# A change to a kernel

A Trainium2 kernel in Tile. Each change is traced through the code before it is run; then its result is given, and at the end why.

## The inputs

From the reference program:

~~~python
kernel_name = 'mk_pixart_seq_d1_seqx_r4_5fe24f'
~~~

The reference program's inputs, by name, type and shape:

~~~text
x: float32 [16, 256, 256]
cond_1024: float32 [16, 256]
ctx_1024: float32 [16, 256, 256]
L0_xcond_W_mod: float32 [256, 1536]
L0_xcond_b_mod: float32 [1536]
L0_xcond_W_qkv: float32 [256, 768]
L0_xcond_b_qkv: float32 [768]
L0_xcond_W_proj: float32 [256, 256]
L0_xcond_b_proj: float32 [256]
L0_xcond_W_qc: float32 [256, 256]
L0_xcond_b_qc: float32 [256]
L0_xcond_W_kvc: float32 [256, 512]
L0_xcond_b_kvc: float32 [512]
L0_xcond_W_cproj: float32 [256, 256]
L0_xcond_b_cproj: float32 [256]
L0_xcond_W_mlp1: float32 [256, 1024]
L0_xcond_b_mlp1: float32 [1024]
L0_xcond_W_mlp2: float32 [1024, 256]
L0_xcond_b_mlp2: float32 [256]
~~~

## The kernel

This version passes the check below. Parts that the changes do not touch are left out, as marked.

~~~python
from collections import defaultdict
from itertools import islice, zip_longest
from contextlib import ExitStack
import concourse.bass as bass
import concourse.tile as tile
from concourse import mybir
from concourse.masks import make_identity
from concourse._compat import with_exitstack
F32 = mybir.dt.float32
F32R = mybir.dt.float32r
AF = mybir.ActivationFunctionType
ALU = mybir.AluOpType
AX = mybir.AxisListType
P = 128
EPS = 1e-6
@with_exitstack
def pixart_block(
    ctx: ExitStack,
    tc: tile.TileContext,
    x, cond, ctxt,
    W_mod, b_mod, W_qkv, W_proj, b_proj, W_qc, W_kvc,
    W_cproj, b_cproj, W_mlp1, W_mlp2, b_mlp2, bias_rows,
    out,
):
    nc = tc.nc
    B, N, H = x.shape
    NH = 16
    HD = H // NH
    SCALE = HD ** -0.5
    NT = N // P
    KC = H // P
    MLP = W_mlp1.shape[1]
    NF = MLP // P
    class InOrder:
        def __init__(self, eng, on):
            self.eng, self.on = eng, on
        def __getattr__(self, op):
            f = getattr(self.eng, op)
            def issue(*a, **k):
                i = f(*a, **k)
                return tc.keep_in_program_order(i) if self.on else i
            return issue
    E_ = {'M': ((-17, -12, -10, -1, 1), (0, 3, 4, 7, 9), (8, 11, 13, 15)), 'CUT': 8, 'LN': {'s': 'pool', 'c': 'pool', 'q': 'pool'}, 'ON': (1, 1, 1), 'L0': -16, 'L1': 1, 'S0': -7, 'A0': 0, 'T0': 1, 'H': (7, 11, 14, 15), 'S1': 5, 'A1': 7, 'L2': 9, 'T1': 9, 'S2': 32, 'AP': 23, 'DV': (0, 1), 'HP': (1, 0), 'BZ': {}, 'AV': {1: [(1, 2), (1, 3)], 9: [(0, 0), (0, 1)]}, 'AHEAD': (0, 0, 0, 0, 0, 2), 'W1P': [(-9, 1), (-8, 1), (-7, 1), (-6, 1), (-5, 1), (-5, 5), (-4, 1), (-4, 3), (-4, 5), (-3, 1), (-3, 3), (-3, 5), (-2, 1)], 'W2P': [(-4, 7), (-3, 0), (-3, 4), (-3, 6), (-3, 7), (-2, 2), (-2, 4), (-2, 6), (-1, 0), (-1, 1)], 'XP': 1, 'IL': 1, 'MF': 0, 'SH': 4, 'RAMP': 1, 'HA': 1, 'MP': 16, 'W': (7, 1, 0, 0), 'PRE': 'z0qp z0kp load rest ld2 one0 silu b12 brow L0a turn L0b b4 L0d scale T0t sc1 hik lok L1a T0h L1b T0l b4 shift hiq K0a L1d bk loq K0m K0h K0x0 K0x1 K0y0p K0y1p T1t K0l T1h K0l0 K0l1 bq T1l Q0a Q0m Q0h Q0x0 Q0y0p Q0x1 Q0y1p Q0l Q0l0 Q0l1 z1kp z1qp K1a K1b hiv lov Q1a Q1b K1x0 K1x1 K1y0 K1y1 K1l K1l0 K1l1 Q1x0 Q1x1 Q1y0 Q1y1 Q1l Q1l0 Q1l1 L2a L2b L2c V0a V0b bv b5 ld3', 'SL': {(-1, 0): 'V1a', (-1, 1): 'T2t T2h T2p vone z2kp z2qp', (-1, 2): 'V1b', (-1, 3): 'rest', (-1,4): 'M0 rest one1 ld4', (-1, 5): 'K2a L3a', (-1, 6): 'K2m L3b L3p L3c', (-1, 7): 'd3 one2 rest', (0, 0): 'd6 rest', (0, 1): 'rest', (0, 2): 'd3', (0, 4): 'rest', (1, 0): 'rest', (1, 2): 'rest', (1, 4): 'rest', (30, 0): 'd3', (30, 1): 'd2', (30, 2): 'd3', (30, 5): 'd3', (31, 1): 'd2'}}
    PE = InOrder(nc.tensor, True)
    ACT, DVE, POOL, SP = (InOrder(e, True) for e in (nc.scalar, nc.vector, nc.gpsimd, nc.sync))
    const = ctx.enter_context(tc.tile_pool(name="const", bufs=1))
    work = ctx.enter_context(tc.tile_pool(name="work", bufs=2))
    dram = ctx.enter_context(tc.tile_pool(name="dram", bufs=2, space=bass.MemoryType.DRAM))
    psum = ctx.enter_context(tc.tile_pool(name="psum", bufs=2, space=bass.MemoryType.PSUM))
    LONG, SHORT = "gen", "tr"
    ps_turn = [0]
    def ps_gen(name, tag=None):
        if tag is None and ps_turn[0] is not None:
            ps_turn[0] ^= 1
            tag = (SHORT, LONG)[ps_turn[0]]
        tag = tag or SHORT
        return psum.tile([P, 512], F32, tag=tag, name=name, bufs=2)
    wz = const.tile([P, P], F32, name="wz")
    DVE.memset(wz, 0.0)
    ident = const.tile([P, P], F32, name="ident")
    make_identity(nc, ident)
    mhalf = const.tile([P, 2], F32, name="mhalf")
    POOL.memset(mhalf, -0.5)
    big = [const.tile([P, 2, 8, N], F32R, name=f"big{i}") for i in range(3)]
    vts = [const.tile([P, NT, NH, 32], F32, name=f"v{i}") for i in range(3)]
    wself = const.tile([P, 16, H], F32R, name="wself")
    ones = const.tile([8, N], F32, name="ones")
    DVE.memset(ones, 1.0)
    BMOD, BQKV, BQC, BKVC, BM1 = 0, 12, 18, 20, 24
    ct_ = work.tile([B, 2, H], F32, tag="qkh", name="c_sb", bufs=3)
    c_sb, th = ct_[:, 0], ct_[:, 1]
    SP.dma_start(c_sb, cond)
    X = {}
    def tok(ap, b):
        return ap[b].rearrange("(t p) h -> p t h", p=P)
    def load_x(b):
        X[b] = work.tile([P, NT, H], F32, tag="x", name=f"x_{b}", bufs=5)
        SP.dma_start(X[b], tok(x, b))
    brow = const.tile([32, P], F32, name="brow")
    def stage(w_ap, c0, name, tag="pt", bufs=5, t=None, q=SP):
        if t is None:
            t = work.tile([P, KC, H], F32, tag=tag, name=name, bufs=bufs)
        q.dma_start(t, w_ap[:, c0:c0 + H].rearrange("(k p) c -> p k c", p=P))
        return t
    def split(hi, lo, src, eng=POOL, hp=0):
        (DVE, POOL, ACT)[E_['HP'][hp]].tensor_copy(hi, src) if E_['HP'][hp] < 2 else ACT.copy(hi, src)
        eng.tensor_tensor(lo, src, hi, ALU.subtract)
    def wtile(name, c):
        return [const.tile([P, KC, c], F32R, name=f"{name}{s}") for s in ("h", "l")]
# ... lines 90 to 92 left out
    cpT = const.tile([P, 12, B], F32, name="cpT")
    bqkv = const.tile([P, 6, B], F32, name="bqkv")
    sc1 = const.tile([P, 2, 2, B], F32, name="sc1")
    bT = const.tile([P, 32], F32, name="bT")
    sT = const.tile([P, KC, B], F32, name="sT")
    cb = const.tile([P, H], F32, name="cb")
    gd = dram.tile([B, 4, H], F32, name="gd", bufs=1)
    cd = dram.tile([1, H], F32, name="cd", bufs=1)
    st = psum.tile([P, 2, 512], F32, tag="st", name="st", bufs=1)
    sp = psum.tile([P, 2, 512], F32, tag="s", name="s", bufs=1)
    spots = []
    def cols(dst, src, rhs, bias, name):
        pst = st[:, len(spots) % 2, 2 * B * len(spots):]
        spots.append(name)
        n = 0
        for w in src:
            for t in range(w.shape[2] // P):
                for k in range(KC):
                    PE.matmul(pst[:, n * B:(n + 1) * B], w[:, k, t * P:(t + 1) * P], rhs[:, k],
                              start=(k == 0), stop=(k == KC - 1))
                n += 1
        DVE.tensor_tensor(dst, pst[:, :n * B].rearrange("p (n b) -> p n b", b=B),
                          bias.unsqueeze(2).to_broadcast([P, n, B]), ALU.add)
    def cols_wide(dst, w, lhs, bias, name):
        row = work.tile([B, H], F32, tag="xg", name=f"row_{name}")
        pst = ps_gen(f"ps_{name}")
        for k in range(KC):
            PE.matmul(pst[:B, :H], lhs[:, k], w[:, k], start=(k == 0), stop=(k == KC - 1))
        ACT.copy(row, pst[:B, :H])
        yield
        pst = ps_gen(f"psc_{name}")
        for n in range(KC):
            PE.transpose(pst[:, n * B:(n + 1) * B], row[:, n * P:(n + 1) * P], ident[:B, :B])
        DVE.tensor_tensor(dst, pst[:, :KC * B].rearrange("p (n b) -> p n b", b=B),
                          bias.unsqueeze(2).to_broadcast([P, KC, B]), ALU.add)
    def busy(n, where):
        for _ in range(n):
            PE.matmul(where[:, :P], wz, wz, start=True, stop=True)
    ts = [work.tile([P, 2, KC, H], F32, tag="pt", name=f"wf{i}", bufs=5) for i in range(3)]
    wm0, wm1, wk, wq, wv = (ts[i // 2][:, i % 2] for i in range(5))
    dummy = const.tile([P, 2], F32, name="dummy")
    def f_load():
        X[0] = work.tile([P, NT, H], F32, tag="x", name="x_0", bufs=5)
        ACT.dma_start(X[0], tok(x, 0))
        stage(W_mod, H, "", t=wm1)
        SP.dma_start(brow, bias_rows)
        stage(W_qkv, H, "", t=wk)
        stage(W_mod, 0, "", t=wm0)
        stage(W_qkv, 0, "", t=wq)
        load_x(1)
        stage(W_qkv, 2 * H, "", t=wv)
    def f_silu():
        ACT.activation(dummy, mhalf, AF.Tanh)
        ACT.activation(th, c_sb, AF.Tanh, scale=0.5)
        DVE.scalar_tensor_tensor(th, th, 1.0, c_sb, ALU.add, ALU.mult)
    def f_turn():
        pst = st[:, 1, 480:]
        for k in range(KC):
            PE.transpose(pst[:, k * B:(k + 1) * B], th[:, k * P:(k + 1) * P], ident[:B, :B])
        ACT.mul(sT.rearrange("p k b -> p (k b)"), pst[:, :KC * B], 0.5)
    def f_brow():
        pst = sp[:, 1, :32]
        PE.transpose(pst[:, :32], brow, ident[:32, :32])
        ACT.copy(bT, pst[:, :32])
    def f_scale():
        cols(cpT[:, 2:4], [wm1], sT, bT[:, BMOD + 2:BMOD + 4], "scale")
    def f_sc1():
        DVE.tensor_scalar(sc1[:, 0], cpT[:, 2:4], 1.0, None, ALU.add)
    def f_shift():
        cols(cpT[:, 0:2], [wm0], sT, bT[:, BMOD:BMOD + 2], "shift")
    def f_b(i):
        w = (wq, wk, wv)[i]
        cols(bqkv[:, 2 * i:2 * i + 2], [w], cpT, bT[:, BQKV + 2 * i:BQKV + 2 * i + 2], "b" + "qkv"[i])
    def f_hi(i):
        ACT.copy((Wq, Wk, Wv)[i][0], (wq, wk, wv)[i])
    def f_lo(i):
        w = (Wq, Wk, Wv)[i]
        (POOL if i < 2 else DVE).tensor_tensor(w[1], (wq, wk, wv)[i], w[0], ALU.subtract)
    def setup_rest():
        gb = work.tile([B, 2, 2, H], F32, tag="pt", name="gb", bufs=5)
        gA, bb = gb[:, 0], gb[:, 1]
        bc = const.tile([1, H], F32, name="bc")
# ... lines 175 to 180 left out
        pst = ps_gen("ps_ga")
# ... lines 182 to 185 left out
        pst = ps_gen("ps_pb")
# ... lines 187 to 192 left out
        pst = ps_gen("ps_cb")
# ... lines 194 to 213 left out
    def layernorm(src, name):
        o = Box()
        def stats():
            o.st = work.tile([P, NT, 6], F32, tag="bnst", name=f"st_{name}")
            for t in range(NT):
                DVE.bn_stats(o.st[:, t], src()[:, t])
        def rstd(power=True):
            o.mv = work.tile([P, NT, 2], F32, tag="bnmv", name=f"mv_{name}")
            for t in range(NT):
                DVE.bn_aggr(o.mv[:, t], o.st[:, t])
            o.rs = work.tile([P, NT], F32, tag="rstd", name=f"rs_{name}")
            DVE.tensor_scalar(o.rs, o.mv[:, :, 1], EPS, None, ALU.add)
            if power:
                o.pow()
        def pow():
            POOL.tensor_tensor(o.rs, o.rs, mhalf, ALU.pow)
        def apply(eng=E_['LN'].get(name[0])):
            o.xn = work.tile([P, NT, H], F32, tag="xn", name=f"xn_{name}", bufs=3)
            if eng == "act":
                nb = work.tile([P, NT], F32, tag="nb", name=f"nb_{name}")
                DVE.scalar_tensor_tensor(nb, o.mv[:, :, 0], -1.0, o.rs, ALU.mult, ALU.mult)
            for t in range(NT):
                if eng == "act":
                    ACT.activation(o.xn[:, t], src()[:, t], AF.Identity, bias=nb[:, t:t + 1],
                                   scale=o.rs[:, t:t + 1])
                else:
                    (DVE if eng == "dve" else POOL).tensor_scalar(
                        o.xn[:, t], src()[:, t], o.mv[:, t, 0:1], o.rs[:, t:t + 1],
                        ALU.subtract, ALU.mult)
        o.steps, o.pow = [stats, rstd, apply], pow
        return o
    def transposed(src, name, scale=None, pool=False):
        o = Box()
        def turn():
            o.ps = ps_gen(f"psT_{name}", SHORT)
            for f in range(KC):
                for t in range(NT):
                    PE.transpose(o.ps[:, f * N + t * P:f * N + (t + 1) * P],
                                 src()[:, t, f * P:(f + 1) * P], ident)
        def high():
            hi = work.tile([P, KC, N], F32R, tag="xTh", name=f"xTh_{name}", bufs=5)
            lo = work.tile([P, KC, N], F32R, tag="xTl", name=f"xTl_{name}", bufs=5)
            o.xT = (hi, lo)
            if scale is None:
                ACT.copy(hi.rearrange("p k n -> p (k n)"), o.ps)
            else:
                for f in range(KC):
                    ACT.activation(hi[:, f], o.ps[:, f * N:(f + 1) * N], AF.Identity, scale=scale[f])
        def low():
            hi, lo = o.xT
            if scale is None:
                DVE.tensor_tensor(lo.rearrange("p k n -> p (k n)"), o.ps,
                                  hi.rearrange("p k n -> p (k n)"), ALU.subtract)
            else:
                for f in range(KC):
                    DVE.scalar_tensor_tensor(lo[:, f], o.ps[:, f * N:(f + 1) * N], scale[f],
                                             hi[:, f], ALU.mult, ALU.subtract)
        def low_pool():
            hi, lo = o.xT
            y = work.tile([P, KC, N], F32, tag="y", name=f"y_{name}", bufs=2)
            if scale is None:
                ACT.copy(y.rearrange("p k n -> p (k n)"), o.ps)
            else:
                for f in range(KC):
                    ACT.activation(y[:, f], o.ps[:, f * N:(f + 1) * N], AF.Identity, scale=scale[f])
            POOL.tensor_tensor(lo, y, hi, ALU.subtract)
        o.parts = [turn, high, low]
        o.low_pool = low_pool
        o.turn, o.high, o.low = turn, high, low_pool if pool else low
        return o
    def mm3(dst, W, f, xT):
        n = 0
        for k in range(KC):
            for a, b in ((W[0], xT[0]), (W[0], xT[1]), (W[1], xT[0])):
                PE.matmul(dst, a[:, k, f * P:(f + 1) * P], b[:, k],
                          start=(n == 0), stop=(n == 3 * KC - 1))
                n += 1
    def mm3_tok(dst, xT, t, W, kn=KC, start=True, stop=True):
        n = 0
        for k in range(kn):
            for a, b in ((xT[0], W[0]), (xT[0], W[1]), (xT[1], W[0])):
                PE.matmul(dst, a[:, k, t * P:(t + 1) * P], b[:, k],
                          start=(start and n == 0), stop=(stop and n == 3 * kn - 1))
                n += 1
    def lane(o, half):
        rows = slice(half * 64, half * 64 + 64)
        for low in (False, True):
            for f in range(2):
                for k in range(KC):
                    for a, b in (((1, 0),) if low else ((0, 0), (0, 1))):
                        xT, W = o.src.xT, o.W
                        x_, w_ = xT[a][rows, k], W[b][rows, k]
                        if o.tok:
                            x_ = x_[:, f * P:(f + 1) * P]
                        else:
                            w_ = w_[:, f * P:(f + 1) * P]
                        PE.matmul(o.ps[:, f * N:(f + 1) * N], *((x_, w_) if o.tok else (w_, x_)),
                                  start=o.fresh, stop=(half == 1 and low and k == KC - 1),
                                  skip_group_check=True)
                        o.fresh = False
                        yield
    def lanes(x, y):
        if x:
            x.ps, x.fresh = ps_gen(f"ps_{x.name}", LONG), True
        return zip_longest(*(lane(o, half) for half, o in enumerate((x, y)) if o))
    def run(steps, n=12):
        for _ in islice(steps, n):
            pass
    def to_stack(W, src, bias, dst, which, name):
        o = Box()
        lo_row = (2, 1)[which]
        o.W, o.src, o.tok, o.name = W, src, False, name
        def first():
            o.ps = ps_gen(f"ps_{name}", LONG)
            mm3(o.ps[:, 0:N], W, 0, src.xT)
        def third():
            mm3(o.ps[:, N:], W, 1, src.xT)
        def second():
            third()
            high()
        def high():
            o.hi = work.tile([P, KC, N], F32R, tag="qkh", name=f"h_{name}", bufs=3)
            for f in range(KC):
                ACT.activation(o.hi[:, f], o.ps[:, f * N:(f + 1) * N], AF.Identity, bias=bias[f])
        def low():
            o.lo = work.tile([P, KC, N], F32R, tag="qkl", name=f"l_{name}", bufs=3)
            for f in range(KC):
                DVE.scalar_tensor_tensor(o.lo[:, f], o.ps[:, f * N:(f + 1) * N], bias[f], o.hi[:, f],
                                         ALU.add, ALU.subtract)
        def low_pool():
            o.lo = work.tile([P, KC, N], F32R, tag="qkl", name=f"l_{name}", bufs=3)
            y = work.tile([P, KC, N], F32, tag="A", name=f"y_{name}", bufs=1)
            for f in range(KC):
                ACT.activation(y[:, f], o.ps[:, f * N:(f + 1) * N], AF.Identity, bias=bias[f])
            POOL.tensor_tensor(o.lo, y, o.hi, ALU.subtract)
        def send(f, part, q=SP):
            row = f * 64 + ((0, 3 - lo_row)[part] if part < 2 else lo_row)
            q.dma_start(dst[row:row + 4 * HD - 3:4].bitcast(F32), (o.hi if part < 2 else o.lo)[:, f].bitcast(F32))
        def send_all():
            for part in range(3):
                for f in range(KC):
                    send(f, part)
        o.send = send
        o.parts = [first, second, low]
        o.third = third
        o.low_pool = low_pool
        o.high, o.low = high, low
        o.send_high = lambda: [send(f, part) for part in range(2) for f in range(KC)]
        o.send_low = lambda: [send(f, 2) for f in range(KC)]
        o.steps = [first, second, lambda: (low(), send_all())]
        return o
    def to_v(W, src, vt, name):
        o = Box()
        o.W, o.src, o.tok, o.name = W, src, True, f"v_{name}"
        def first():
            o.ps = ps_gen(f"psv_{name}", SHORT)
            mm3_tok(o.ps[:, 0:H], src.xT, 0, W)
        def second():
            mm3_tok(o.ps[:, H:], src.xT, 1, W)
            keep()
        def keep():
            ACT.copy(vt[:, :, :, 0:HD], o.ps.rearrange("p (t h i) -> p t h i", t=NT, h=NH))
        o.steps = [first, second]
        o.keep = keep
        return o
    X1 = {}
    G = {}
    X2d = dram.tile([B, N, H], F32, name="x2d", bufs=1)
    def load(u):
        if u.kind == "s":
            load_x(u.b)
        else:
            u.ct = work.tile([P, NT, H], F32, tag="c", name=f"c_{u.b}")
            SP.dma_start(u.ct, tok(ctxt, u.b))
    def bc_t(ap):
        return ap.unsqueeze(1).to_broadcast([P, NT, H])
    def build_pre(u):
        b = u.b
        u.mx = None
        if u.kind == "s":
            ln = layernorm(lambda: X[b], f"s{b}")
            u.ln = [ln]
            T = transposed(lambda: ln.xn, f"s{b}", [sc1[:, 0, f, b:b + 1] for f in range(KC)])
            u.T = [T]
            u.K = to_stack(Wk, T, [bqkv[:, 2 + f, b:b + 1] for f in range(KC)], u.k, 1, f"k{b}")
            u.Q = to_stack(Wq, T, [bqkv[:, f, b:b + 1] for f in range(KC)], u.q, 0, f"q{b}")
            u.V = to_v(Wv, T, u.v, f"s{b}")
        else:
            lc = layernorm(lambda: u.ct, f"c{b}")
            lx = layernorm(lambda: X1[b], f"q{b}")
            u.ln = [lc, lx]
            Tc = transposed(lambda: lc.xn, f"c{b}", pool=True)
            Tx = transposed(lambda: lx.xn, f"q{b}", pool=True)
            u.T = [Tc, Tx]
            u.K = to_stack(Wkc, Tc, [bT[:, BKVC + f:BKVC + f + 1] for f in range(KC)], u.k, 1, f"kc{b}")
            u.Q = to_stack(Wqc, Tx, [bT[:, BQC + f:BQC + f + 1] for f in range(KC)], u.q, 0, f"qc{b}")
            u.V = to_v(Wvc, Tc, u.v, f"c{b}")
    def build_post(u):
        b, name = u.b, f"{u.kind}{u.b}"
        W = Wp if u.kind == "s" else Wcp
        o = Box()
        def begin():
            if u.kind == "c":
                return
            G[b] = work.tile([P, 2, H], F32, tag="g", name=f"g_{b}", bufs=3)
            SP.dma_start(G[b].rearrange("p a h -> p (a h)"),
                         gd[b, 0:2].rearrange("a h -> (a h)").partition_broadcast(P))
        def gate():
            if u.kind == "c":
                return
            o.xg = work.tile([P, NT, H], F32, tag="xg", name=f"xg_{b}")
            POOL.tensor_tensor(o.xg, X[b], bc_t(G[b][:, 1]), ALU.add)
        def turn(hf):
            o.ps = ps_gen(f"psA{hf}_{name}", SHORT)
            for t in range(NT):
                for r in range(2):
                    PE.transpose(o.ps[:, (2 * t + r) * P:(2 * t + r + 1) * P],
                                 u.oT[hf][:, r, t * P:(t + 1) * P], ident)
        def norm(hf):
            if hf == 0:
                o.A = work.tile([P, NT, H], F32, tag="A", name=f"A_{name}", bufs=1)
            pv = o.ps.rearrange("p (x h c) -> p x h c", x=4, h=4)
            rc = work.tile([P, 4, 4, 1], F32, tag="rc", name=f"rc{hf}_{name}")
            DVE.reciprocal(rc, pv[:, :, :, HD:HD + 1])
            A = o.A.rearrange("p t (r f) -> p (t r) f", r=2)[:, :, 64 * hf:64 * hf + 64]
            DVE.tensor_tensor(A.rearrange("p x (h i) -> p x h i", h=4),
                              pv[:, :, :, 0:HD], rc.to_broadcast([P, 4, 4, HD]), ALU.mult)
        aT = transposed(lambda: o.A, f"a{name}", pool=True)
        def proj(half):
            if half == 0:
                o.ps = ps_gen(f"psP_{name}")
            for t in range(NT):
                for k in range(KC):
                    for a, b in (((1, 0),) if half else ((0, 0), (0, 1))):
                        PE.matmul(o.ps[:, t * H:(t + 1) * H], aT.xT[a][:, k, t * P:(t + 1) * P], W[b][:, k],
                                  start=(half == t == k == b == 0), stop=(half == 1 and t == NT - 1 and k == KC - 1),
                                  skip_group_check=True)
        def end():
            t1 = work.tile([P, NT, H], F32, tag="t1", name=f"t1_{name}")
            o.t1 = t1
            ACT.copy(t1.rearrange("p t h -> p (t h)"), o.ps)
        def add():
            t1 = o.t1
            if u.kind == "s":
                POOL.tensor_tensor(t1, t1, bc_t(G[b][:, 0]), ALU.mult)
                X1[b] = work.tile([P, NT, H], F32, tag="x1", name=f"x1_{b}", bufs=5)
                POOL.tensor_tensor(X1[b], o.xg, t1, ALU.add)
            else:
                POOL.tensor_tensor(t1, t1, X1[b], ALU.add)
                o.out = t1
        def store():
            if u.kind == "c":
                SP.dma_start(tok(X2d, b), o.out)
        o.W, o.src, o.tok, o.name = W, aT, True, f"P_{name}"
        o.aT, o.begin, o.gate, o.turn, o.norm, o.proj, o.end, o.add, o.store = aT, begin, gate, turn, norm, proj, end, add, store
        u.post = o
        o.hurry = u.kind == "s" and b in (0, B - 1)
    def heads(g):
        return [(par, 2 * g + j) for j in range(2) for par in range(2)]
    turn_of_s = [0]
    def s_tile(u, g, par, t, bank=None, home=sp):
        alone = bank is None
        if alone:
            turn_of_s[0] ^= 1
            bank = turn_of_s[0]
        apart = isinstance(home, tuple)
        for j in range(2):
            PE.matmul((home[bank] if apart else home[:, bank])[:, j * N:(j + 1) * N],
                      u.q[par * 64:par * 64 + 63, 2 * g + j, t * P:(t + 1) * P],
                      u.k[par * 64:par * 64 + 63, 2 * g + j, :], start=True, stop=True)
            if j == 0:
                yield
        if u.mx is None:
            u.mx = work.tile([P, 2, 2, 4, NT], F32, tag="mx", name=f"mx_{u.n}", bufs=3)
        mx = u.mx.rearrange("p f r a t -> p r f a t")
        a = slice(2 * (g % 2), 2 * (g % 2) + 2)
        if alone or apart:
            src = home[bank] if apart else sp[:, bank]
            DVE.tensor_reduce(mx[:, par, g // 2, a, t], src.rearrange("p (j n) -> p j n", j=2),
                              AX.X, ALU.max)
        elif bank == 1:
            DVE.tensor_reduce(mx[:, :, g // 2, a, t], home.rearrange("p r (j n) -> p r j n", j=2),
                              AX.X, ALU.max)
        yield
    def m_part(u, hf):
        pst = ps_gen(f"psm_{u.n}_{hf}", SHORT)
        PE.transpose(pst[:16, :P], u.mx[:, hf].rearrange("p r a t -> p (r a t)"), ident)
        m = work.tile([16, P], F32R, tag="m", name=f"m_{u.n}_{hf}", bufs=1)
        ACT.mul(m, pst[:16, :P], -1.0)
        for par in range(2):
            SP.dma_start(u.q[par * 64 + 63:par * 64 + 64, 4 * hf:4 * hf + 4, :].bitcast(F32),
                         m[par * 8:(par + 1) * 8].bitcast(F32))
    def t_part(u, pair, par, st):
        for c in range(NT):
            PE.matmul(st[:, par, c * N:(c + 1) * N],
                      u.k[par * 64:par * 64 + 64, pair, c * P:(c + 1) * P],
                      u.q[par * 64:par * 64 + 64, pair, :], start=True, stop=True)
            if c == 0:
                yield
        yield
    def exp(u, pair, st):
        u.pt[pair] = work.tile([P, 2, NT, N], F32, tag="pt", name=f"pt_{u.n}_{pair}", bufs=5)
        ACT.activation(u.pt[pair].rearrange("p r c n -> p (r c n)"), st.rearrange("p r n -> p (r n)"),
                       AF.Exp, scale=SCALE)
    later = []
    def exps():
        for f in later:
            f()
        later.clear()
    def in_turn(*pieces):
        for _ in range(2):
            for f in pieces:
                next(f)
    def av_part(u, g):
        if g % 2 == 0:
            u.po = ps_gen(f"o_{u.n}_{g}", SHORT).rearrange("p (g n) -> p g n", g=2)
        for c in range(NT):
            for h in range(4):
                par, pair = g % 2, g // 2 * 4 + h
                PE.matmul(u.po[h * 32:(h + 1) * 32, g % 2], u.v[:, c, par * 8 + pair], u.pt[pair][:, par, c],
                          start=(c == 0), stop=(c == NT - 1), tile_position=(0, h * 32))
        if g % 2 == 1:
            oT = work.tile([P, 2, N], F32, tag="oT", name=f"oT_{u.n}_{g}")
            last = u.n == nu - 1 and g == 3
            (DVE.tensor_copy if last else ACT.copy)(oT.rearrange("p g n -> p (g n)"),
                                                    u.po.rearrange("p g n -> p (g n)"))
            u.oT.append(oT)
# ... lines 541 to 546 left out
    for n, (kind, b) in enumerate(seq):
        u = Box()
        u.n, u.kind, u.b = n, kind, b
        u.qk, u.v = big[n % 3], vts[n % 3]
        u.q, u.k = u.qk[:, 0], u.qk[:, 1]
        u.oT, u.pt = [], {}
        units.append(u)
    nu = len(units)
    M = {}
    def mlp_load(b):
        m = M[b] = Box()
        m.h, m.hT = {}, {}
        m.xt = work.tile([P, NT, H], F32, tag="x", name=f"x2_{b}", bufs=5)
        SP.dma_start(m.xt, tok(X2d, b))
        m.ln = layernorm(lambda: m.xt, f"m{b}")
    def mlp_bias(b):
        POOL.tensor_tensor(M[b].xt, M[b].xt, bc_t(cb), ALU.add)
    def mlp_stats(b):
        M[b].ln.steps[0]()
        M[b].ln.steps[1]()
    def mlp_apply(b):
        M[b].ln.steps[2]("dve")
    def mlp_residual(b):
        m = M[b]
        m.g = work.tile([P, 2, H], F32, tag="g", name=f"gm_{b}", bufs=3)
        SP.dma_start(m.g.rearrange("p a h -> p (a h)"),
                     gd[b, 2:4].rearrange("a h -> (a h)").partition_broadcast(P))
        m.xg = work.tile([P, NT, H], F32, tag="xg", name=f"xmg_{b}")
        DVE.tensor_tensor(m.xg, m.xt, bc_t(m.g[:, 1]), ALU.add)
    def mlp_T(b):
        m = M[b]
        pst = ps_gen(f"psT_m{b}", SHORT)
# ... lines 579 to 582 left out
        y = work.tile([P, KC, N], F32, tag="y", name=f"xTf_m{b}", bufs=2)
        hi, lo = (Wkc, Wqc)[b % 2]
# ... lines 585 to 594 left out
        m.xT = (hi, lo)
    NCH = NF // 2
    def mlp_first(b, c, park=None):
        ph = ps_gen(f"ph_{b}_{c}", LONG).rearrange("p (j n) -> p j n", j=2)
        for j in range(2):
            mm3(ph[:, j], W1, 2 * c + j, M[b].xT)
        if park is not None:
            kept = work.tile([P, 2, N], F32, tag=park[0], name=f"hk_{b}_{c}", bufs=park[1])
            for j in range(2):
                f = BM1 + 2 * c + j
                DVE.tensor_scalar(kept[:, j], ph[:, j], bT[:, f:f + 1], None, ALU.add)
            ph = kept
        M[b].h[c] = ph
    def mlp_gelu(b, c):
        ph = M[b].h.pop(c)
        hf = work.tile([P, 2, N], F32, tag="pt", name=f"hf_{b}_{c}", bufs=5)
        hh = work.tile([P, 2, N], F32R, tag="qkh", name=f"hh_{b}_{c}", bufs=3)
        hl = work.tile([P, 2, N], F32R, tag="qkl", name=f"hl_{b}_{c}", bufs=3)
# ... lines 613 to 621 left out
    def mlp_second(b, c):
# ... lines 623 to 629 left out
        if c == NCH - 1:
            t1 = work.tile([P, NT, H], F32, tag="t1", name=f"mt_{b}")
            for t in range(NT):
                DVE.tensor_tensor(t1[:, t], m.po[t], m.g[:, 0], ALU.mult)
            y = work.tile([P, NT, H], F32, tag="x1", name=f"y_{b}", bufs=5)
# ... lines 635 to 639 left out
    def mlp_w1():
# ... lines 641 to 651 left out
        mod = (x for p in parts for x in (p, p))
        def cut(j):
            c = slice(j * H, (j + 1) * H)
            split(W1[0][:, :, c], W1[1][:, :, c], wf[j], hp=1)
# ... lines 656 to 673 left out
    def mlp_w2():
        wf = []
        for j in range(4):
            wf.append(work.tile([P, 2, H], F32, tag="x", name=f"w2_{j}", bufs=5))
# ... lines 678 to 680 left out
        gB, bb = [work.tile([B, 2, H], F32, tag="c", name=n) for n in ("gB", "bb2")]
# ... lines 682 to 687 left out
        pst = ps_gen("ps_gm")
# ... lines 689 to 696 left out
    at = defaultdict(list)
    w1, w2, rest = mlp_w1(), mlp_w2(), setup_rest()
    u0, u1 = units[:2]
    def one_rows(i):
        for par in range(2):
            SP.dma_start(big[i][par * 64 + 63:par * 64 + 64, 1].bitcast(F32), ones)
# ... lines 703 to 759 left out
    for p, ws in E_['SL'].items():
        at[p] += [word[w] for w in ws.split()]
    ACT.on, POOL.on, SP.on = E_['ON']
    at_end = defaultdict(list)
    def end(p, f, *a):
        at_end[p // 16 - 1, p % 16].append(lambda: f(*a))
    for b, ps in enumerate(E_['M']):
        for p, f in zip(ps, (mlp_load, mlp_bias, mlp_stats, mlp_apply, mlp_T)):
            end(p, f, b)
    for c, p in enumerate(E_['H']):
        end(p, mlp_first, 0, c, (("c", 2), ("x1", 5))[c // 2])
    def unit(n):
        return units[n] if 0 <= n < nu else None
    def visit(n, k, home=sp):
        v, e = unit(n + 1), k
        s = []
        if v:
            s = [s_tile(v, e // 2, par, e % 2, par, home) for par in range(2)]
        if n < 0:
            in_turn(*s)
            return
        bank = sp if n == nu - 1 and k % 2 else st
        t = [t_part(units[n], k, par, bank) for par in range(2)]
        in_turn(*s)
        in_turn(*t)
        later.append(lambda: exp(units[n], k, bank))
    def beat(n, k):
        if n < 0:
            visit(n, k, (st, sp)[k % 2])
            return
        cur, prev, nxt = unit(n), unit(n - 1), unit(n + 1)
        q2, q3, q4 = (v if v and v.n >= m else None
                      for v, m in zip(map(unit, (n + 2, n + 3, n + 4)), (1, 2, 3)))
        p1, p2, p3 = (v and v.post for v in map(unit, (n - 1, n - 2, n - 3)))
        whole = n > nu - 4
        if n - 2 > nu - 5:
            p2 = None
        if n - 3 > nu - 5 or p3 and p3.hurry:
            p3 = None
        q3T = q3
        lc = q4 if q4 and q4.kind == "c" else None
        ls = q4 if q4 and q4.kind == "s" else None
        lx = q3 if q3 and q3.kind == "c" else None
        late = lx and lx.b in (0, 1, B - 2, B - 1)
        early = lc if lc and lc.b not in (0, 1, B - 2, B - 1) else None
        if k == 0 and q2:
            q2.K.high()
            q2.K.send_high()
        if k == 2 and p2:
            p2.end()
        if k == 4 and q2:
            q2.Q.high()
            q2.Q.send_high()
        if k == 6 and q2:
            q2.V.keep()
        light = k == 6 and nxt and 3 < n < nu - 4 and not lx
        home = sp
        if light:
            home = sp[:, 0], ps_gen("s1", SHORT)
        elif nxt and n * 8 + k >= nu * 8 - 17 and k % 2:
            home = ps_gen("s0", LONG), ps_gen("s1", LONG)
        visit(n, k, home)
        if k == 0:
            if cur:
                m_part(cur, 1)
            exps()
            if prev:
                av_part(prev, 2)
                av_part(prev, 3)
            if q2:
                q2.K.low()
                q2.K.send_low()
            if p3:
                p3.add()
            if ls and n > 0:
                load(ls)
            if lc:
                lc.ln[0].steps[0]()
            if p1:
                p1.gate()
        elif k == 1:
            exps()
            run(lanes(q2 and q2.Q, p2))
            if lc:
                lc.ln[0].steps[1]()
                lc.ln[0].steps[2]()
        elif k == 2:
            exps()
            if prev:
                p1.turn(1)
            if q3T:
                q3T.T[0].turn()
                q3T.T[0].high()
            if prev:
                p1.norm(1)
            if p2 and p2.hurry:
                p2.add()
        elif k == 3:
            exps()
            if q3T and q3T.kind == "s":
                q3T.T[0].low()
            run(lanes(q2 and q2.V, q2 and q2.Q))
            if q3T and q3T.kind == "c":
                q3T.T[0].low()
        elif k == 4:
            if nxt:
                m_part(nxt, 0)
            exps()
            if cur:
                av_part(cur, 0)
                av_part(cur, 1)
            if prev:
                p1.aT.turn()
                p1.aT.high()
            if q2:
                q2.Q.low()
                q2.Q.send_low()
            if p3:
                p3.store()
            if late:
                for f in lx.ln[1].steps:
                    f()
            if ls and not late:
                ls.ln[0].steps[0]()
                ls.ln[0].steps[1](False)
        elif k == 5:
            exps()
            run(lanes(q3 and q3.K, q2 and q2.V))
            if prev:
                p1.aT.low()
            if ls and late:
                for f in ls.ln[0].steps:
                    f()
            elif ls:
                ls.ln[0].pow()
                ls.ln[0].steps[2]()
            if early:
                early.ln[1].steps[0]()
            v = unit(n + 5)
            if v and v.kind == "c":
                load(v)
        elif k == 6:
            exps()
            if cur:
                cur.post.begin()
                cur.post.turn(0)
            if lx:
                lx.T[1].turn()
                lx.T[1].high()
            if early:
                early.ln[1].steps[1]()
                early.ln[1].steps[2]()
            if prev and whole:
                p1.proj(0)
                p1.proj(1)
        elif k == 7:
            exps()
            run(lanes(None if whole else p1, q3 and q3.K))
            if prev and whole:
                p1.end()
                p1.add()
                p1.store()
            if cur:
                cur.post.norm(0)
            if lx:
                lx.T[1].low()
    ps_turn[0] = None
    for n in range(-1, nu):
        ACT.on = E_['ON'][0] or n >= nu - 1
        for k in range(8):
            beat(n, k)
            for f in at[n, k]:
                f()
            if (n - nu, k) in W1P:
                next(w1, None)
            if (n - nu, k) in W2P:
                next(w2, None)
            for q in (2 * k, 2 * k + 1):
                for f in at_end[n - nu, q]:
                    f()
    last = units[-1]
    av_part(last, 2)
    av_part(last, 3)
    o = last.post
    pst = iter([lambda: o.turn(1), lambda: o.norm(1),
                lambda: (o.aT.turn(), o.aT.high()), o.aT.low,
                lambda: o.proj(0), lambda: o.proj(1), lambda: (o.end(), o.add(), o.store())])
    chunks = [(b, c) for b in range(B) for c in range(NCH)]
    mlp_first(*chunks[4])
    mlp_gelu(*chunks[0])
    next(pst)()
    mlp_first(*chunks[5])
    next(pst)()
    for i, (b, c) in enumerate(chunks):
        ACT.on = i < E_['AP']
# ... lines 955 to 962 left out
        for _, f in zip(range(1), pst):
# ... lines 964 to 973 left out
_P = 'L0_xcond_'
_INS = ['x', 'cond_1024', 'ctx_1024'] + [_P + n for n in (
    'W_mod', 'b_mod', 'W_qkv', 'W_proj', 'b_proj', 'W_qc', 'W_kvc',
    'W_cproj', 'b_cproj', 'W_mlp1', 'W_mlp2', 'b_mlp2')] + ['bias_rows']
_OUTS = [((16, 256, 256), 'float32')]
def _layout(inputs):
    import numpy as _np
    def heads_inner(a):
        s = a.shape
        return a.reshape(s[:-1] + (s[-1] // 128, 8, 16)).swapaxes(-1, -2).reshape(s)
# ... lines 984 to 991 left out
def kernel(**inputs):
# ... lines 993 to 999 left out
    for name, a in _layout(inputs).items():
        arrays[f"in_{name}_dram"] = a
        args.append(nc.dram_tensor(f"in_{name}_dram", a.shape, _mybir.dt.from_np(a.dtype), kind="ExternalInput").ap())
    for i, (shape, dtype) in enumerate(_OUTS):
        dt = _mybir.dt.from_np(_np.dtype(dtype))
        args.append(nc.dram_tensor(f"out_{i}_dram", shape, dt, kind="ExternalOutput").ap())
# ... lines 1006 to 1010 left out
~~~

## The check

Each version is built for the chip and then run in the instruction-level simulator with its race detector on. The run must end, and the outputs must be finite and agree with the reference within bounds. A version can fail by a data race, a semaphore race, a deadlock, NaN or inf, wrong values, a read of memory that it has not written, or a refusal by the build. The simulator fills memory that was never written with NaN and refuses most reads of bytes that still belong to an earlier tile. Tile gives a tile its slot at its first write; tiles of one tag take their slots in the order in which the code first writes them, while other ready work may be reordered; a deadlock over slots is found when the kernel is built. The race detector takes semaphore waits and drains, with what follows from them, as order. Queue order serves between TensorE's matmuls and transposes, except in the row-tile case below; on another engine it does not order a compute instruction's write after an earlier compute instruction's read, whatever the distance. It also counts as data races, when nothing orders them, two engines on one PSUM bank and 32-partition quadrant, reads included; two matmuls from different row tiles of one tiling mode into one bank and quadrant; and two Pool instructions in which different Q7 cores both read or both write the same 16 partitions, the cores being counted from each operand's start partition. A wait on an engine's compute instruction covers its earlier compute instructions. Most reads of SBUF or PSUM bytes last written under another tensor's name are refused, padding included.

## Change 1, to the kernel above

~~~diff
--- before.py
+++ after.py
@@ -1,5 +1,5 @@
 from collections import defaultdict
-from itertools import islice, zip_longest
+from itertools import chain, islice, zip_longest
 from contextlib import ExitStack
 import concourse.bass as bass
 import concourse.tile as tile
@@ -63,6 +63,9 @@
     POOL.memset(mhalf, -0.5)
     big = [const.tile([P, 2, 8, N], F32R, name=f"big{i}") for i in range(3)]
     vts = [const.tile([P, NT, NH, 32], F32, name=f"v{i}") for i in range(3)]
+    mxs = [const.tile([P, 160], F32, name=f"mx{i}") for i in range(3)]
+    for t_ in mxs:
+        POOL.memset(t_, 0.0)
     wself = const.tile([P, 16, H], F32R, name="wself")
     ones = const.tile([8, N], F32, name="ones")
     DVE.memset(ones, 1.0)
@@ -242,14 +245,47 @@
                         ALU.subtract, ALU.mult)
         o.steps, o.pow = [stats, rstd, apply], pow
         return o
+    def whole(pieces, o):
+        for i, p in enumerate(pieces):
+            PE.transpose(o.ps[:, i * P:(i + 1) * P], p, ident)
+    def after(name):
+        gate = PE.nop()
+        tc.add_manual_dep(gate.ins, name, mybir.DependencyInfo(
+            mybir.DependencyClass.Sync, mybir.DependencyReason.DATA), reason="one bank, two halves of the array")
+    def half_turns(pieces, o):
+        done = []
+        def half(h):
+            rows = slice(64 * h, 64 * h + 64)
+            for i, p in enumerate(pieces):
+                if i == 0 and done:
+                    after(done[0])
+                ins = PE.transpose(o.ps[:, i * P + 64 * h:i * P + 64 * h + 64], p[rows], ident[rows, rows])
+                if i == len(pieces) - 1:
+                    done.append(ins.ins.name)
+                yield
+        return half(0), half(1)
     def transposed(src, name, scale=None, pool=False):
         o = Box()
+        def pieces():
+            o.ps = ps_gen(f"psT_{name}", SHORT)
+            return [src()[:, t, f * P:(f + 1) * P] for f in range(KC) for t in range(NT)]
         def turn():
-            o.ps = ps_gen(f"psT_{name}", SHORT)
-            for f in range(KC):
-                for t in range(NT):
-                    PE.transpose(o.ps[:, f * N + t * P:f * N + (t + 1) * P],
-                                 src()[:, t, f * P:(f + 1) * P], ident)
+            whole(pieces(), o)
+        def halves():
+            return half_turns(pieces(), o)
+        def evac():
+            y = o.y = work.tile([P, KC, N], F32, tag="y", name=f"y_{name}", bufs=2)
+            if scale is None:
+                ACT.copy(y.rearrange("p k n -> p (k n)"), o.ps)
+            else:
+                for f in range(KC):
+                    ACT.activation(y[:, f], o.ps[:, f * N:(f + 1) * N], AF.Identity, scale=scale[f])
+        def cut():
+            hi = work.tile([P, KC, N], F32R, tag="xTh", name=f"xTh_{name}", bufs=5)
+            lo = work.tile([P, KC, N], F32R, tag="xTl", name=f"xTl_{name}", bufs=5)
+            o.xT = (hi, lo)
+            POOL.tensor_copy(hi, o.y)
+            POOL.tensor_tensor(lo, o.y, hi, ALU.subtract)
         def high():
             hi = work.tile([P, KC, N], F32R, tag="xTh", name=f"xTh_{name}", bufs=5)
             lo = work.tile([P, KC, N], F32R, tag="xTl", name=f"xTl_{name}", bufs=5)
@@ -280,6 +316,7 @@
         o.parts = [turn, high, low]
         o.low_pool = low_pool
         o.turn, o.high, o.low = turn, high, low_pool if pool else low
+        o.halves, o.evac, o.cut = halves, evac, cut
         return o
     def mm3(dst, W, f, xT):
         n = 0
@@ -297,6 +334,8 @@
                 n += 1
     def lane(o, half):
         rows = slice(half * 64, half * 64 + 64)
+        if half:
+            after(o.seen)
         for low in (False, True):
             for f in range(2):
                 for k in range(KC):
@@ -307,17 +346,20 @@
                             x_ = x_[:, f * P:(f + 1) * P]
                         else:
                             w_ = w_[:, f * P:(f + 1) * P]
-                        PE.matmul(o.ps[:, f * N:(f + 1) * N], *((x_, w_) if o.tok else (w_, x_)),
-                                  start=o.fresh, stop=(half == 1 and low and k == KC - 1),
-                                  skip_group_check=True)
+                        ins = PE.matmul(o.ps[:, f * N:(f + 1) * N], *((x_, w_) if o.tok else (w_, x_)),
+                                        start=o.fresh, stop=(half == 1 and low and k == KC - 1),
+                                        skip_group_check=True)
+                        o.seen = ins.ins.name
                         o.fresh = False
                         yield
-    def lanes(x, y):
+    def lane0(x):
         if x:
             x.ps, x.fresh = ps_gen(f"ps_{x.name}", LONG), True
-        return zip_longest(*(lane(o, half) for half, o in enumerate((x, y)) if o))
-    def run(steps, n=12):
-        for _ in islice(steps, n):
+        return lane(x, 0) if x else iter(())
+    def lane1(y):
+        return lane(y, 1) if y else iter(())
+    def beside(a, b):
+        for _ in zip_longest(chain(*a), chain(*b)):
             pass
     def to_stack(W, src, bias, dst, which, name):
         o = Box()
@@ -389,7 +431,7 @@
         return ap.unsqueeze(1).to_broadcast([P, NT, H])
     def build_pre(u):
         b = u.b
-        u.mx = None
+        u.mx = mxs[u.n % 3]
         if u.kind == "s":
             ln = layernorm(lambda: X[b], f"s{b}")
             u.ln = [ln]
@@ -423,12 +465,13 @@
                 return
             o.xg = work.tile([P, NT, H], F32, tag="xg", name=f"xg_{b}")
             POOL.tensor_tensor(o.xg, X[b], bc_t(G[b][:, 1]), ALU.add)
+        def pieces(hf):
+            o.ps = ps_gen(f"psA{hf}_{name}", SHORT)
+            return [u.oT[hf][:, r, t * P:(t + 1) * P] for t in range(NT) for r in range(2)]
         def turn(hf):
-            o.ps = ps_gen(f"psA{hf}_{name}", SHORT)
-            for t in range(NT):
-                for r in range(2):
-                    PE.transpose(o.ps[:, (2 * t + r) * P:(2 * t + r + 1) * P],
-                                 u.oT[hf][:, r, t * P:(t + 1) * P], ident)
+            whole(pieces(hf), o)
+        def halves(hf):
+            return half_turns(pieces(hf), o)
         def norm(hf):
             if hf == 0:
                 o.A = work.tile([P, NT, H], F32, tag="A", name=f"A_{name}", bufs=1)
@@ -466,7 +509,7 @@
                 SP.dma_start(tok(X2d, b), o.out)
         o.W, o.src, o.tok, o.name = W, aT, True, f"P_{name}"
         o.aT, o.begin, o.gate, o.turn, o.norm, o.proj, o.end, o.add, o.store = aT, begin, gate, turn, norm, proj, end, add, store
-        u.post = o
+        u.post, o.halves = o, halves
         o.hurry = u.kind == "s" and b in (0, B - 1)
     def heads(g):
         return [(par, 2 * g + j) for j in range(2) for par in range(2)]
@@ -483,26 +526,31 @@
                       u.k[par * 64:par * 64 + 63, 2 * g + j, :], start=True, stop=True)
             if j == 0:
                 yield
-        if u.mx is None:
-            u.mx = work.tile([P, 2, 2, 4, NT], F32, tag="mx", name=f"mx_{u.n}", bufs=3)
-        mx = u.mx.rearrange("p f r a t -> p r f a t")
+        mx = u.mx[:, 128 * (g // 2):128 * (g // 2) + 16].rearrange("p (r a t) -> p r a t", r=2, a=4)
         a = slice(2 * (g % 2), 2 * (g % 2) + 2)
         if alone or apart:
             src = home[bank] if apart else sp[:, bank]
-            DVE.tensor_reduce(mx[:, par, g // 2, a, t], src.rearrange("p (j n) -> p j n", j=2),
+            DVE.tensor_reduce(mx[:, par, a, t], src.rearrange("p (j n) -> p j n", j=2),
                               AX.X, ALU.max)
         elif bank == 1:
-            DVE.tensor_reduce(mx[:, :, g // 2, a, t], home.rearrange("p r (j n) -> p r j n", j=2),
+            DVE.tensor_reduce(mx[:, :, a, t], home.rearrange("p r (j n) -> p r j n", j=2),
                               AX.X, ALU.max)
         yield
     def m_part(u, hf):
-        pst = ps_gen(f"psm_{u.n}_{hf}", SHORT)
-        PE.transpose(pst[:16, :P], u.mx[:, hf].rearrange("p r a t -> p (r a t)"), ident)
-        m = work.tile([16, P], F32R, tag="m", name=f"m_{u.n}_{hf}", bufs=1)
-        ACT.mul(m, pst[:16, :P], -1.0)
+        u.pm = ps_gen(f"psm_{u.n}_{hf}", SHORT)
+        PE.transpose(u.pm[:, :P], u.mx[:, 32 * hf:32 * hf + P], ident)
+        m_send(u, hf)
+    def m_halves(u, hf):
+        o = Box()
+        o.ps = u.pm = ps_gen(f"psm_{u.n}_{hf}", SHORT)
+        return half_turns([u.mx[:, 32 * hf:32 * hf + P]], o)
+    def m_send(u, hf):
+        m = work.tile([P, P], F32R, tag="m", name=f"m_{u.n}_{hf}", bufs=1)
+        at = 96 * hf
+        ACT.mul(m[at:at + 16], u.pm[at:at + 16, :P], -1.0)
         for par in range(2):
             SP.dma_start(u.q[par * 64 + 63:par * 64 + 64, 4 * hf:4 * hf + 4, :].bitcast(F32),
-                         m[par * 8:(par + 1) * 8].bitcast(F32))
+                         m[at + par * 8:at + (par + 1) * 8].bitcast(F32))
     def t_part(u, pair, par, st):
         for c in range(NT):
             PE.matmul(st[:, par, c * N:(c + 1) * N],
@@ -783,7 +831,10 @@
         in_turn(*s)
         in_turn(*t)
         later.append(lambda: exp(units[n], k, bank))
+    none = (), ()
+    rest_x = rest_y = ()
     def beat(n, k):
+        nonlocal rest_x, rest_y
         if n < 0:
             visit(n, k, (st, sp)[k % 2])
             return
@@ -791,12 +842,11 @@
         q2, q3, q4 = (v if v and v.n >= m else None
                       for v, m in zip(map(unit, (n + 2, n + 3, n + 4)), (1, 2, 3)))
         p1, p2, p3 = (v and v.post for v in map(unit, (n - 1, n - 2, n - 3)))
-        whole = n > nu - 4
+        apart = n > nu - 4
         if n - 2 > nu - 5:
             p2 = None
         if n - 3 > nu - 5 or p3 and p3.hurry:
             p3 = None
-        q3T = q3
         lc = q4 if q4 and q4.kind == "c" else None
         ls = q4 if q4 and q4.kind == "s" else None
         lx = q3 if q3 and q3.kind == "c" else None
@@ -819,10 +869,8 @@
         elif nxt and n * 8 + k >= nu * 8 - 17 and k % 2:
             home = ps_gen("s0", LONG), ps_gen("s1", LONG)
         visit(n, k, home)
+        exps()
         if k == 0:
-            if cur:
-                m_part(cur, 1)
-            exps()
             if prev:
                 av_part(prev, 2)
                 av_part(prev, 3)
@@ -838,39 +886,33 @@
             if p1:
                 p1.gate()
         elif k == 1:
-            exps()
-            run(lanes(q2 and q2.Q, p2))
+            m = m_halves(cur, 1) if cur else none
+            x, y = lane0(q2 and q2.Q), lane1(p2)
+            beside([m[0], x], [islice(y, 4), m[1], y])
+            if cur:
+                m_send(cur, 1)
             if lc:
                 lc.ln[0].steps[1]()
                 lc.ln[0].steps[2]()
         elif k == 2:
-            exps()
-            if prev:
-                p1.turn(1)
-            if q3T:
-                q3T.T[0].turn()
-                q3T.T[0].high()
-            if prev:
-                p1.norm(1)
+            T = q3.T[0].halves() if q3 else none
+            A = p1.halves(1) if prev else none
+            x, y = lane0(q2 and q2.V), lane1(q2 and q2.Q)
+            beside([T[0], A[0], islice(x, 2)], [islice(y, 10)])
+            rest_x, rest_y = [x], [T[1], A[1], y]
             if p2 and p2.hurry:
                 p2.add()
         elif k == 3:
-            exps()
-            if q3T and q3T.kind == "s":
-                q3T.T[0].low()
-            run(lanes(q2 and q2.V, q2 and q2.Q))
-            if q3T and q3T.kind == "c":
-                q3T.T[0].low()
+            beside(rest_x, rest_y)
+            if q3:
+                q3.T[0].evac()
+                q3.T[0].cut()
+            if prev:
+                p1.norm(1)
         elif k == 4:
-            if nxt:
-                m_part(nxt, 0)
-            exps()
             if cur:
                 av_part(cur, 0)
                 av_part(cur, 1)
-            if prev:
-                p1.aT.turn()
-                p1.aT.high()
             if q2:
                 q2.Q.low()
                 q2.Q.send_low()
@@ -883,10 +925,15 @@
                 ls.ln[0].steps[0]()
                 ls.ln[0].steps[1](False)
         elif k == 5:
-            exps()
-            run(lanes(q3 and q3.K, q2 and q2.V))
+            m = m_halves(nxt, 0) if nxt else none
+            aT = p1.aT.halves() if prev else none
+            x, y = lane0(q3 and q3.K), lane1(q2 and q2.V)
+            beside([m[0], islice(x, 7), aT[0], x], [islice(y, 2), aT[1], m[1], y])
+            if nxt:
+                m_send(nxt, 0)
             if prev:
-                p1.aT.low()
+                p1.aT.evac()
+                p1.aT.cut()
             if ls and late:
                 for f in ls.ln[0].steps:
                     f()
@@ -899,30 +946,30 @@
             if v and v.kind == "c":
                 load(v)
         elif k == 6:
-            exps()
             if cur:
                 cur.post.begin()
-                cur.post.turn(0)
-            if lx:
-                lx.T[1].turn()
-                lx.T[1].high()
+            T = lx.T[1].halves() if lx else none
+            A = cur.post.halves(0) if cur else none
+            y = lane1(q3 and q3.K)
+            beside([T[0], A[0]], [islice(y, 8 if lx else 4)])
+            rest_y = [T[1], A[1], y]
             if early:
                 early.ln[1].steps[1]()
                 early.ln[1].steps[2]()
-            if prev and whole:
+            if prev and apart:
                 p1.proj(0)
                 p1.proj(1)
         elif k == 7:
-            exps()
-            run(lanes(None if whole else p1, q3 and q3.K))
-            if prev and whole:
+            beside([lane0(None if apart else p1)], rest_y)
+            if lx:
+                lx.T[1].evac()
+                lx.T[1].cut()
+            if prev and apart:
                 p1.end()
                 p1.add()
                 p1.store()
             if cur:
                 cur.post.norm(0)
-            if lx:
-                lx.T[1].low()
     ps_turn[0] = None
     for n in range(-1, nu):
         ACT.on = E_['ON'][0] or n >= nu - 1
~~~

### Trace

1. Hunks in order.
- Import of `chain`.
- `mxs`: three const tiles `[128,160]` fp32, zeroed by `POOL.memset`.
- `whole`, `after` (PE nop plus a Sync edge), `half_turns` (transposes from rows 0-63 and rows 64-127 into one PSUM tile `o.ps`); `transposed` gains `halves`, `evac` (ACT, tag `y`), `cut` (POOL, tags `xTh`, `xTl`).
- The new steps are exported on `o`.
- `lane`: `after(o.seen)` before half 1; `lanes` and `run` become `lane0`, `lane1`, `beside` (tag `gen`).
- `u.mx = mxs[u.n % 3]`.
- `build_post`: `pieces`, `halves` on tag `tr`, exported on `o`.
- `s_tile`, `m_part`, `m_halves`, `m_send`: new `mx` columns, `m` is `[128,128]` used from partition `96*hf`.
- `beat`: `exps()` hoisted; the work of k=0..7 moves; `whole` is renamed `apart`.

2. Sizes. `o.ps[:, f*N:(f+1)*N]` fills 512 columns with two values of f, and the output is `(16,256,256)`. So N=H=256, NT=KC=2, B=16. A lane yields 2·2·2 + 2·2·1 = 12 matmuls. A T, A or aT half has 4 pieces, an m half has 1.

3. Do the `mx` indices agree? For g=0,1 `s_tile` writes columns 0..15, for g=2,3 columns 128..143. `u.mx[:, 32*hf:32*hf+P]` reads 0..127 for hf=0 and 32..159 for hf=1. Column 128 becomes output row 96, and `at = 96*hf` reads rows 96..111. The other columns are written under the same name by the memset. `m[at+par*8:...]` lies inside what `ACT.mul` wrote. `m_send(cur,1)` at k=1 precedes `t_part` of pair 4 at k=4, and `m_send(nxt,0)` at k=5 precedes pair 0 of the next unit. Indices and order hold.

4. Operands. `p[rows]` and `ident[rows, rows]` both start at partition 64·h. The output is 128 partitions × 64 fp32 columns at `i*P+64*h`, at most column 511. `cut` reads `o.y` in SBUF, so POOL stays off PSUM, and all its operands start at partition 0, so each core keeps its own 16 partitions. SBUF grows by 3×640 bytes less the dropped `mx` tag; the total cannot be formed from the printed lines.

5. Is `o.seen` set before half 1? Q: `lane0` at k=1 is exhausted, `lane1` starts at k=2. V: `lane0` runs 2 at k=2 and 10 at k=3, `lane1` at k=5. K: k=5 then k=6. Projection: `lane0(p1)` at k=7 unless `n > nu-4`; `lane1(p2)` at the next k=1 unless `n-2 > nu-5`, which is the same cut shifted by one. Each gate names the last half-0 matmul. The prologue words (lines 703-759) are left out.

6. Slots of tag `tr` (2). k=0: `po`, freed by the copy to `oT`. k=1: m. k=2: T and A, both held until `evac` and `norm(1)` at k=3. k=4: `po`. k=5: m and aT. k=6: A plus one of T (`lx`), `s1` (`light`, needs `not lx` and `n < nu-4`) or `proj` (`apart`, where `q3` is None). The printed beats never need a third slot. One difference: A was freed within k=2 before, and now both slots are held across `at[1,2]`, which runs `rest`. A PE write to a new `tr` tile there would precede `T[1]` in PE order and deadlock the build. Which step of `setup_rest` falls there is in left-out lines, so this stays open.

7. Slots of tag `gen` (2). V is first written at k=2 after `p2.end()` at the top of that beat frees the projection tile; Q holds the other. K at k=5 follows `Q.low()` at k=4. The projection at k=7 follows `V.keep()` at k=6. No cycle appears.

8. The gate in `half_turns`: `if i == 0 and done: after(done[0])`. `done` is filled only at the last piece of a half. A half that starts while the other is unfinished gets no gate at all. The Trainium skill, "PSUM — Partial Sum Buffer", states that different row tiles may not write one bank at the same time and that software has to synchronise them. The check counts this as a data race, and queue order does not serve across row tiles of one tiling mode in one bank and quadrant.

9. k=1: `m[0]` is step 0 on the left. `m[1]` is step 4, or step 0 on the right when `p2` is None; `zip_longest` advances the left first, so `done` is set and the gate is issued. k=2→3 and k=6→7: half 0 is exhausted a beat before half 1, which is gated.

10. k=5, middle trip: `beside([m[0], islice(x,7), aT[0], x], [islice(y,2), aT[1], m[1], y])`. `aT[1]` runs steps 2..5 and fills `done`. `aT[0]` starts at step 8 and is gated on it. `m[1]` at step 6 is gated on step 0. This spacing depends on `x` having at least the 7 items.

11. k=5, n=nu-3: `q3 = unit(nu)` is None, so `x = iter(())`. `q2` and `prev` exist. Left: step 0 `m[0]`, steps 1..4 `aT[0]`. Right: steps 0,1 `y`, steps 2..5 `aT[1]`. `aT[0]` starts at step 1 with `done` empty, which needs no gate since nothing precedes it. `aT[1]` starts at step 2 with `done` still empty, since it is filled at step 4. PE sequence: piece 1 from rows 0-63 into columns 128..191, then piece 0 from rows 64-127 into columns 64..127, both in the bank of `psT_a…`, all four quadrants. No nop stands between them. Any wait that Tile adds there, such as one on the DVE writer of `o.A`, which was issued at k=3, is on work issued before these transposes and says nothing about them. Two row tiles of the 64-row mode write one bank unordered.

12. k=5, n=nu-2: `x` and `y` are both empty. `aT[1]` runs steps 0..3, `aT[0]` steps 1..4, interleaved, with `done` empty at both starts. n=nu-1: `m` is `none` too, and both halves start at step 0. The same conflict occurs three times.

13. Remaining moves. `T[0].cut()` at k=3 precedes K at k=5; `aT.cut()` at k=5 precedes `proj` at k=6 and `lane0` at k=7; `T[1].cut()` at k=7 precedes Q at the next k=1. Tag `y` has one short-lived tile per `evac`. Tag `A` (1 slot) is read last at k=5 and rewritten at k=7.

14. Weighing. The slot deadlock of step 6 and an SBUF refusal would come at build time, but both rest on unseen lines and are only possible. The ungated halves of steps 11 and 12 follow from printed lines on every schedule, because PE is kept in program order. The forecast is that the run reaches n=nu-3, k=5, and the detector reports a PSUM bank conflict between the two row tiles of `aT`.

Verdict before the run: it fails with a data race (chance of passing: 5 in 100).

### Result

The version failed with a data race.

~~~text
PsumBankConflict: PSUM bank conflict (core 0): PE WRITE(psT_ac12_11324) and the earlier PE WRITE(psT_ac12_11324) both use PSUM bank 5, partitions 0-31, and nothing orders them: the earlier instruction is PE instruction #7016 and engine PE is only synchronized with PE instructions through #7003. PSUM collision: two Tensor Engine matmuls from different row tiles (stationary operands at SBUF partitions 0 and 64, tiling mode 64x128) write the same PSUM bank quadrant (partitions 0-127 and 0-127) without ordering. The PE array runs different row tiles of one tiling mode concurrently; on trn2 this is NRT error 1004 (PSUM_COLLISION) at 4 or more fp32 columns per matmul and silently wrong sums at 1-2 columns.
Prior Instruction I-11330 :  PE Matmult out=[dt.float32@psT_ac12_11324_set+128:[[512, 128], [1, 64]]] in=[dt.float32@ident_68_set:[[128, 64], [1, 64]], dt.float32@A_c12_11099_set+256:[[512, 64], [1, 128]]] start_tensor_calc=True stop_tensor_calc=True is_transpose=True tile_size=(64, 128) tile_position=(0, 0) 
Current Instruction I-11331 :  PE Matmult out=[dt.float32@psT_ac12_11324_set+64:[[512, 128], [1, 64]]] in=[dt.float32@ident_68_set+8256:[[128, 64], [1, 64]], dt.float32@A_c12_11099_set+32768:[[512, 64], [1, 128]]] start_tensor_calc=True stop_tensor_calc=True is_transpose=True tile_size=(64, 128) tile_position=(64, 0) 
~~~

## Trying a fix

Step 11 found this, and step 12 its repeats: the write at +128 from SBUF partition 0 is piece 1 of `aT[0]` in `psT_ac12_11324`, the write at +64 from partition 64 is piece 0 of `aT[1]`, ungated. Without `q3`, `aT[0]` must follow a finished `aT[1]`.

~~~diff
--- before.py
+++ after.py
@@ -929,5 +929,8 @@
             aT = p1.aT.halves() if prev else none
             x, y = lane0(q3 and q3.K), lane1(q2 and q2.V)
-            beside([m[0], islice(x, 7), aT[0], x], [islice(y, 2), aT[1], m[1], y])
+            if q3:
+                beside([m[0], islice(x, 7), aT[0], x], [islice(y, 2), aT[1], m[1], y])
+            else:
+                beside([m[0]], [islice(y, 2), aT[1], aT[0], m[1], y])
             if nxt:
                 m_send(nxt, 0)
~~~

In the last three beats at k=5 `aT[1]` now fills `done` before `aT[0]` starts, so the gate is issued; `m[0]` still starts at step 0, ahead of `m[1]`. No tile is added and the order of slots stays. The run never reached the beats after this one, so a second fault may lie in the tail, where left-out lines for the MLP take part. That is the main doubt. Chance of passing: 77 in 100.

The patched version passed the check.

The patched version passed; it was not run on a chip. The patch cures the fault: in all three tail trips `done` is filled before `aT[0]` starts. "`aT[0]` must follow a finished `aT[1]`" is too strong, since the reverse order would do too. At n=nu-3 it issues `aT[0]` in one chain ahead of the rest of `y`, and not beside `y` as a middle trip does. `half_turns` still omits its gate silently if an unfinished half overlaps, so a refusal there would be worth adding.

## Why change 1 failed

The rule comes from the Trainium skill, "PSUM — Partial Sum Buffer": two row tiles may not write one bank and quadrant unordered. Before the change `turn` used whole 128-row transposes, for which queue order serves. A chip would be harmed: each transpose writes 64 fp32 columns, and the page gives error 1004 from 4 columns up.

The trace in hindsight. Step 11 decided it: of the three tail trips only n=nu-3 gives its pair of writes as the first conflict. Step 10 overstates with "at least the 7 items": `aT[1]` fills `done` at step 5, so 5 items, a start at step 6, would already gate `aT[0]`. Steps 4, 5 and 6 leaned on left-out lines. The version built and ran, which settles the `tr` slot deadlock of step 6 and the SBUF doubt of step 4. The two further conflicts of step 12 were not reached in the failing run; the patched version does not have them, since its `else` branch puts `aT[0]` after `aT[1]` in both trips.

To carry over. Where two row-tile halves write one PSUM bank and quadrant and the gate between them is issued only if the other half has already finished, run the interleaving by hand for the trips in which a spacing iterator is empty or short, because `islice` gives no more spacing than the iterator has items left.
